# A change to a kernel

A Trainium2 kernel in raw Bass. Each change is traced through the code before it is run; then its result is given, and at the end why.

## The inputs

From the reference program:

~~~python
kernel_name = 'mk_recurrent_d2_jaxref_r4_f5de78'
~~~

The reference program's inputs, by name, type and shape:

~~~text
L0_attn_x: float32 [8, 512, 256]
L0_attn_w_qkv: float32 [768, 256]
L0_attn_w_swiglu: float32 [512, 256]
L0_attn_w_out: float32 [256, 256]
L0_ffn_router_w1: float32 [256, 128]
L0_ffn_router_w2: float32 [128, 16]
L0_ffn_w1: float32 [16, 256, 512]
L0_ffn_w2: float32 [16, 256, 512]
L0_ffn_w3: float32 [16, 512, 256]
L1_attn_ln_scale: float32 [256]
L1_attn_ln_bias: float32 [256]
L1_attn_wq: float32 [256, 256]
L1_attn_wk: float32 [256, 256]
L1_attn_wv: float32 [256, 256]
L1_ffn_Wr: float32 [256, 8]
L1_ffn_rb: float32 [8]
L1_ffn_W1: float32 [8, 256, 512]
L1_ffn_W2: float32 [8, 512, 256]
L1_ffn_W3: float32 [8, 256, 512]
L1_ffn_Ws1: float32 [256, 512]
L1_ffn_Ws2: float32 [512, 256]
L1_ffn_Ws3: float32 [256, 512]
~~~

## The kernel

This version passes the check below. Parts that the changes do not touch are left out, as marked.

~~~python
import numpy as np
import concourse.bass as bass
from concourse import mybir
from contextlib import ExitStack
F32 = mybir.dt.float32
F32R = mybir.dt.float32r
I32 = mybir.dt.int32
U32 = mybir.dt.uint32
ALU = mybir.AluOpType
ACT = mybir.ActivationFunctionType
AX = mybir.AxisListType
P = 128
NB, S, D = 8, 512, 256
NTOK = NB * S
T = S // P
DC = D // P
NT = NTOK // P
RH = 128
E0, FF, CAP = 16, 512, 64
FC = FF // P
E1, TOP = 8, 2
GS = 256
NG = ((NTOK * TOP + E1 * (GS - 1)) // GS + 1) // 2 * 2
NX = NG * GS // S
NH, HD = 16, 16
QH = 4
NQ = NH // QH
ROW = D + 2
LN_EPS, LN1_EPS, RMS_EPS, CUM_EPS = 1e-5, 1e-6, 1.1920929e-07, 1e-6
def at(ap, i):
    names = "abcdef"[: len(ap.shape) - 1]
    inner = " ".join(names[1:])
    return ap[bass.ds(i, 1)].rearrange(f"o {names[0]} {inner} -> (o {names[0]}) {inner}")
# ... lines 34 to 41 left out
        self.eng, self.sem, self.per_turn, self.base, self.n = eng, sem, per_turn, turn * per_turn, 0
# ... lines 43 to 49 left out
class Room:
    def __init__(self, nc, ctx, tag):
        self.nc, self.ctx, self.tag = nc, ctx, tag
    def sb(self, name, shape, dt=F32):
        return self.ctx.enter_context(self.nc.sbuf_tensor(self.tag + name, list(shape), dt))
    def banks(self, n):
        return [self.ctx.enter_context(self.nc.psum_tensor(f"{self.tag}bank{i}", [P, 512], F32)) for i in range(n)]
    def sem(self, name):
        return self.ctx.enter_context(self.nc.semaphore(self.tag + name))
# ... lines 59 to 71 left out
def choose_tokens(nc, R, k):
    sb, sem = R.sb, R.sem
# ... lines 74 to 79 left out
    rows, share = sb("rows", [P, 2, CAP]), sb("share", [P, 2, CAP])
# ... lines 81 to 83 left out
    with nc.Block() as block:
        @block.gpsimd
        def _(pool):
            nc.gpsimd.iota(row0[:], pattern=[[0, 1]], base=0, channel_multiplier=1).then_inc(row0_done, 1)
        @block.tensor
        def _(pe):
            for t in range(T):
                ins = nc.tensor.transpose(B[0][:, t * P:(t + 1) * P], k.logits[:, t].rearrange("p b e -> p (b e)"), k.ident[:])
            ins.then_inc(lgT, 1)
            pe.wait_ge(listed, 1)
            nc.tensor.transpose(B[1][:, 0:P], rows[:].rearrange("p a c -> p (a c)"), k.ident[:])
            nc.tensor.transpose(B[2][:, 0:P], share[:].rearrange("p a c -> p (a c)"), k.ident[:]).then_inc(listedT, 1)
        @block.scalar
        def _(act):
            act.wait_ge(nm, 1)
            nc.scalar.activation(ex[:], B[0][:], ACT.Exp, bias=neg_max[:], accum_out=total[:]).then_inc(exp_done, 1)
        @block.vector
        def _(dve):
# ... lines 102 to 140 left out
def layer0_norm(nc, R, k, m, x_b, xn_b, f_b, w):
    sb, sem = R.sb, R.sem
# ... lines 143 to 146 left out
    hT = sb("hT", [P, 2, S])
# ... lines 148 to 151 left out
    with nc.Block() as block:
        @block.sync
        def _(sp):
            def load_x(n):
                sp.wait_ge(x_in[n % 2], 16 * (n // 2))
                sp.dma_start(x[n][:], at(x_b, n)).then_inc(x_in[n % 2], 16)
            load_x(0)
            load_x(1)
            sp.dma_start(rw1[:], w["rw1"]).then_inc(r_in, 16)
            sp.dma_start(rw2[:], w["rw2"]).then_inc(r_in, 16)
            sp.dma_start(m.wqkv[:], w["wqkv"]).then_inc(m.w_in, 16)
            for n in range(NB):
                if n + 2 < NB:
                    load_x(n + 2)
                sp.wait_ge(xn_done, n + 1)
                sp.dma_start(at(xn_b, n), xn[n % 2][:]).then_inc(xn_out[n % 2], 16)
            sp.dma_start(m.wout[:], w["wout"]).then_inc(m.w_in, 16)
            for c in range(NB):
                sp.dma_start(at(f_b, c), k.pad[:, :, 0:D]).then_inc(m.zeroed, 16)
            for u in range(2):
                sp.wait_ge(xn_out[u], 16 * NB // 2)
        @block.tensor
        def _(pe):
            def transpose_x(n):
                u = n % 2
                pe.wait_ge(xn_done, n + 1)
                if n >= 2:
                    pe.wait_ge(xT_sb, n - 1)
                for ch in range(DC):
                    for t in range(T):
                        ins = nc.tensor.transpose(B[2 * u + ch][:, t * P:(t + 1) * P], xn[u][:, t, ch * P:(ch + 1) * P], k.ident[:])
                ins.then_inc(xT_ps, 1)
            def hidden(n):
                pe.wait_ge(xT_sb, n + 1)
                if n >= 2:
                    pe.wait_ge(h_sb, n - 1)
                for ch in range(DC):
                    ins = nc.tensor.matmul(B[4 + n % 2][:], rw1[:, ch, :], m.xnT[:, n, ch, :], start=ch == 0, stop=ch == DC - 1)
                ins.then_inc(h_ps, 1)
            def logits(n):
                pe.wait_ge(h_sb, n + 1)
                if n >= 2:
                    pe.wait_ge(lg_sb, n - 1)
                for t in range(T):
                    ins = nc.tensor.matmul(B[6 + n % 2][:, t * E0:(t + 1) * E0], hT[:, n % 2, t * P:(t + 1) * P], rw2[:], start=True, stop=True)
                ins.then_inc(lg_ps, 1)
            transpose_x(0)
            pe.wait_ge(r_in, 2 * 16)
            for n in range(NB):
                if n + 1 < NB:
                    transpose_x(n + 1)
                hidden(n)
                if n:
                    logits(n - 1)
            logits(NB - 1)
        @block.scalar
        def _(act):
            for n in range(NB):
                act.wait_ge(xT_ps, n + 1)
                for ch in range(DC):
                    ins = nc.scalar.activation(m.xnT[:, n, ch, :], B[2 * (n % 2) + ch][:], ACT.Copy)
                ins.then_inc(xT_sb, 1)
                act.wait_ge(h_ps, n + 1)
                if n >= 2:
                    act.wait_ge(lg_ps, n - 1)
                nc.scalar.activation(hT[:, n % 2, :], B[4 + n % 2][:], ACT.Silu).then_inc(h_sb, 1)
        @block.gpsimd
        def _(pool):
            own = Steps(pool, r_done, 7, 0)
            own.step(nc.gpsimd.memset(m.half[:], -0.5))
            own.wait()
            for n in range(NB):
                pool.wait_ge(veps_done, n + 1)
                nc.gpsimd.tensor_tensor(rstd[:, n, :], veps[:, n, :], m.half[:, 0:T], ALU.pow).then_inc(rstd_done, 1)
            flat_rstd = rstd[:].rearrange("p b t -> p (b t)")
            flat_var = mv[:, :, :, 1].rearrange("p b t -> p (b t)")
            pool.wait_ge(rstd_done, NB)
            own.step(nc.gpsimd.tensor_tensor(small[:, 0, :], flat_rstd, flat_rstd, ALU.mult))
            own.wait()
            own.step(nc.gpsimd.tensor_tensor(small[:, 1, :], small[:, 0, :], flat_var, ALU.mult))
            own.wait()
            land(pool, k)
            own.step(nc.gpsimd.tensor_scalar(small[:, 2, :], small[:, 1, :], RMS_EPS, None, ALU.add))
            own.wait()
            own.step(nc.gpsimd.tensor_tensor(m.r2[:], small[:, 2, :], m.half[:], ALU.pow))
            own.wait()
            own.step(nc.gpsimd.tensor_tensor(m.r2sq[:], m.r2[:], m.r2[:], ALU.mult))
            own.step(nc.gpsimd.tensor_scalar(m.r2neg[:], m.r2[:], -1.0, None, ALU.mult))
            own.wait()
            own.end()
        @block.vector
        def _(dve):
            def statistics(n):
                dve.wait_ge(x_in[n % 2], 16 * (n // 2 + 1))
                dve.wait_ge(stats_done, 2 * T * n)
                land(nc.vector, k)
                for t in range(T):
                    nc.vector.bn_stats(stats[:, t, :], x[n][:, t, :]).then_inc(stats_done, 1)
                dve.wait_ge(stats_done, 2 * T * n + T)
                land(nc.vector, k)
                for t in range(T):
                    nc.vector.bn_aggr(mv[:, n, t, :], stats[:, t, :]).then_inc(stats_done, 1)
                dve.wait_ge(stats_done, 2 * T * (n + 1))
                nc.vector.tensor_scalar(veps[:, n, :], mv[:, n, :, 1], LN_EPS, None, ALU.add).then_inc(veps_done, 1)
            def normalised(n):
                dve.wait_ge(rstd_done, n + 1)
                if n >= 2:
                    dve.wait_ge(xn_out[n % 2], 16 * (n // 2))
                    dve.wait_ge(xT_ps, n - 1)
                for t in range(T):
                    ins = nc.vector.tensor_scalar(xn[n % 2][:, t, :], x[n][:, t, :], mv[:, n, t, 0:1], rstd[:, n, t:t + 1], ALU.subtract, ALU.mult)
                ins.then_inc(xn_done, 1)
            def logits(n):
                dve.wait_ge(lg_ps, n + 1)
                nc.vector.tensor_copy(k.logits[:, :, n, :], B[6 + n % 2][:, 0:T * E0].rearrange("p (t e) -> p t e", e=E0)).then_inc(lg_sb, 1)
            statistics(0)
            for n in range(NB):
                if n + 1 < NB:
                    statistics(n + 1)
                normalised(n)
                if n >= 2:
                    logits(n - 2)
            logits(NB - 2)
            logits(NB - 1)
            dve.wait_ge(lg_sb, NB)
def layer0_mix_and_experts(nc, R, k, m, xn_rows, xn_b, f_rows, xs_g, none_rows, wsw_d, w1_d, w2_d, w3_d):
    sb, sem = R.sb, R.sem
    ST = NB * CAP // P
    small, ssq, scale = sb("small", [P, 4, 2 * T]), sb("ssq", [P, T, 2]), sb("scale", [P, T, 2])
    squares = sb("squares", [P, 2, D])
    qkv, wkv, sums = sb("qkv", [P, T, 3 * D]), sb("wkv", [P, T, 2 * D]), sb("sums", [P, 2, 2 * D])
# ... lines 283 to 286 left out
    raw = [sb(f"raw{i}", s) for i, s in enumerate(([P, DC, FF], [P, DC, FF], [P, FC, D]))]
    w1, w2 = [[[sb(f"{n}{u}{part}", [P, DC, FF], F32R) for part in ("hi", "lo")] for u in range(2)] for n in ("w1", "w2")]
    w3 = [sb("w3" + part, [P, FC, D], F32R) for part in ("hi", "lo")]
    xeT, heT = [[sb(n + part, s, F32R) for part in ("hi", "lo")] for n, s in (("xeT", [P, DC, S]), ("heT", [P, FC, S]))]
    h, sge, ye = sb("h", [P, 2, S]), sb("sge", [P, 2, S]), sb("ye", [P, ST, D])
    xg = [sb(f"xg{u}", [P, ST, D]) for u in range(2)]
# ... lines 293 to 297 left out
    den_steps, y_done, yT_ps, yT_hi, yT_lo = [sem(n) for n in ("den_steps", "y_done", "yT_ps", "yT_hi", "yT_lo")]
# ... lines 299 to 301 left out
    xg_in, f_out = [sem("xg_in0"), sem("xg_in1")], sem("f_out")
    xT_ps, x_hi, x_lo, up_ps, sge_done, h_done, h_hi, h_lo, ye_ps, ye_done = [
        sem(n) for n in ("xT_ps", "x_hi", "x_lo", "up_ps", "sge_done", "h_done", "h_hi", "h_lo", "ye_ps", "ye_done")]
# ... lines 305 to 317 left out
    with nc.Block() as block:
        @block.sync
        def _(sp):
            def load(i, e):
                if e:
                    sp.wait_ge(w_lo, 3 * (e - 1) + i + 1)
                elif i == 0:
                    sp.wait_ge(yT_lo, 1)
                sp.dma_start(raw[i][:], at((w1_d, w2_d, w3_d)[i], e)).then_inc(raw_in[i], 16)
            sp.dma_start(raw[0][:], wsw_d).then_inc(raw_in[0], 16)
            for i in (1, 2, 0):
                load(i, 0)
            sp.dma_start(none_rows, k.pad[:, :, 0:D]).then_inc(filled, 16)
            filling = list(range(NX))
            for kind, a, i in order:
                if kind == "turn":
                    sp.wait_ge(qkv_ps, T * (a + 1))
                    sp.wait_ge(xres_in, 16 * a)
                    sp.dma_start(k.rows[:, a], at(xn_b, a)).then_inc(xres_in, 16)
                elif kind == "up" and i == 2 and a + 1 < E0:
                    load(0, a + 1)
                    load(1, a + 1)
                elif kind == "down" and i == 0 and a + 1 < E0:
                    load(2, a + 1)
                elif kind == "down" and i == 1:
                    for _ in range(2):
                        if filling:
                            sp.dma_start(at(xs_g, filling.pop(0)), k.pad[:]).then_inc(filled, 16)
            sp.wait_ge(filled, (NX + 1) * 16)
        @block.tensor
        def _(pe):
# ... lines 349 to 433 left out
        def _(act):
# ... lines 435 to 515 left out
        def _(pool):
# ... lines 517 to 574 left out
        def _(dve):
# ... lines 576 to 615 left out
            def residual(n):
                dve.wait_ge(out_ps, n + 1)
                dve.wait_ge(xres_in, 16 * (n + 1))
                for i in range(2):
                    part = k.rows[:, n, 2 * i:2 * i + 2, :].rearrange("p t d -> p (t d)")
# ... lines 621 to 667 left out
def layer1_prepare(nc, R, k, x_b, f0_b, x1_b, xn_b, v_b, qk_d, w):
    sb, sem = R.sb, R.sem
    wq, wk, wv, wr = sb("wq", [P, DC, D]), sb("wk", [P, DC, D]), sb("wv", [P, DC, D]), sb("wr", [P, DC, E1])
    lnw, lnb, lnw_row, lnb_row = sb("lnw", [P, DC]), sb("lnb", [P, DC]), sb("lnw_row", [P, D]), sb("lnb_row", [P, D])
    x, f0, g, x1, xn, xa = [[sb(f"{n}{u}", [P, T, D]) for u in range(2)] for n in ("x", "f0", "g", "x1", "xn", "xa")]
# ... lines 673 to 676 left out
    hi, lo = sb("hi", [P, 2 * DC, S], F32R), sb("lo", [P, 2 * DC, S], F32R)
# ... lines 678 to 684 left out
        sem(n) for n in ("g_done", "sg_done", "x1_done", "stats_done", "veps_done", "rstd_done", "small_done", "ra_done", "xn_done", "xa_done", "xas_done", "xall_done",
                         "tr_ps", "tr_sb", "ring_ps", "hi_done", "ring_free", "v_set", "v_ps", "v_sb")]
    def flat(ap):
        return ap.rearrange("p t d -> p (t d)")
    def entry(n, i):
        return NE * n + i
    with nc.Block() as block:
        @block.sync
        def _(sp):
# ... lines 694 to 731 left out
        def _(pe):
# ... lines 733 to 779 left out
        def _(act):
# ... lines 781 to 815 left out
        def _(pool):
# ... lines 817 to 857 left out
        def _(dve):
# ... lines 859 to 885 left out
            def normalised(n):
                u = n % 2
                dve.wait_ge(rstd_done, n + 1)
                if n >= 2:
                    dve.wait_ge(xn_out[u], 16 * (n // 2))
                    dve.wait_ge(tr_ps, 2 * (n - 2) + 1)
                    dve.wait_ge(xa_done, n - 1)
# ... lines 893 to 895 left out
            def again(n):
# ... lines 897 to 904 left out
                ins.then_inc(xa_done, 1)
            def low(n, i):
# ... lines 907 to 909 left out
                nc.vector.tensor_tensor(lo[:, i, :], B[4 + entry(n, i) % 2][:], hi[:, i, :].bitcast(F32), ALU.subtract).then_inc(ring_free, 1)
# ... lines 911 to 948 left out
def layer1_route(nc, R, k, rb_row):
    sb, sem = R.sb, R.sem
# ... lines 951 to 964 left out
    made, rb_in, exp_in, exp_done, counted, ranks, own_sem = [sem(n) for n in ("made", "rb_in", "exp_in", "exp_done", "counted", "ranks", "dve")]
    def over(ap, shape, axis):
        return ap.unsqueeze(axis).broadcast_to(shape)
    with nc.Block() as block:
        @block.sync
        def _(sp):
            sp.dma_start(row[:], rb_row).then_inc(rb_in, 16)
        @block.gpsimd
        def _(pool):
            nc.gpsimd.iota(number[:], pattern=[[1, E1]], base=0, channel_multiplier=0).then_inc(made, 1)
            nc.gpsimd.iota(group[:], pattern=[[1, NG]], base=0, channel_multiplier=0).then_inc(made, 1)
            nc.gpsimd.tensor_tensor(strict[:], k.upper[:], k.ident[:], ALU.subtract).then_inc(made, 1)
        @block.tensor
        def _(pe):
            pe.wait_ge(counted, 1)
            flat = both[:].rearrange("p n e -> p (n e)")
            nc.tensor.matmul(B[0][:, 0:NT * E1], strict[:], flat, start=True, stop=True)
            nc.tensor.matmul(B[1][:, 0:NT * E1], k.ones[:], flat, start=True, stop=True).then_inc(ranks, 1)
        @block.scalar
        def _(act):
            act.wait_ge(exp_in, 1)
            nc.scalar.activation(ex[:], lg[:], ACT.Exp).then_inc(exp_done, 1)
        @block.vector
        def _(dve):
# ... lines 989 to 1010 left out
            v.tensor_tensor(both[:], hot[0][:], hot[1][:], ALU.add).then_inc(counted, 1)
# ... lines 1012 to 1021 left out
            for i in range(TOP):
                own.step(v.scalar_tensor_tensor(k.weight[:, i, :], ex[:, i, :], 0.5, top[:], ALU.mult, ALU.mult))
# ... lines 1024 to 1026 left out
            while step < NT:
                dst = run[turn % 2]
                own.step(v.tensor_copy(dst[:, 0:step, :], src[:, 0:step, :]))
                do(v.tensor_tensor(dst[:, step:, :], src[:, step:, :], src[:, 0:NT - step, :], ALU.add))
                src, step, turn = dst, 2 * step, turn + 1
            do(v.tensor_scalar(cnt[:], src[:, NT - 1, :], float(GS - 1), None, ALU.add))
# ... lines 1033 to 1035 left out
            do(v.tensor_tensor_scan(upto[:], ones8[:], ng[:], 0.0, ALU.mult, ALU.add))
            do(v.tensor_tensor(base[:], upto[:], ng[:], ALU.subtract))
            do(v.tensor_tensor(past[:], over(upto[:], [P, NG, E1], 1), over(groupf[:], [P, NG, E1], 2), ALU.is_le))
            do(v.tensor_reduce(owner[:], past[:], AX.X, ALU.add))
            do(v.tensor_scalar(ownerf[:], owner[:], float(E1 - 1), None, ALU.min))
            own.step(v.tensor_copy(k.owner[:], ownerf[:]))
            do(v.tensor_scalar(base[:], base[:], float(GS), None, ALU.mult))
            do(v.tensor_tensor(tmp[:], src[:], tile_total[:], ALU.subtract))
            do(v.tensor_tensor(tmp[:].rearrange("p n e -> p (n e)"), B[0][:, 0:NT * E1], tmp[:].rearrange("p n e -> p (n e)"), ALU.add))
            do(v.tensor_tensor(tmp[:], tmp[:], over(base[:], [P, NT, E1], 1), ALU.add))
            for i in range(TOP):
# ... lines 1047 to 1053 stand in the diff
    G, NU, NR = NB * NQ, 2 * T, 3
    NF, HC = NB + NX, FC // 2
    assert 2 * GS == S and NF <= G - 1
    qa = [sb(f"qa{i}", [P, 2, S], F32R) for i in range(NR)]
    ka = [sb(f"ka{i}", [P, 2, S], F32R) for i in range(NR)]
    va = [sb(f"va{i}", [P, T, QH * 2 * HD]) for i in range(NR)]
    prob = [sb(f"prob{i}", [P, QH, S]) for i in range(2)]
# ... lines 1061 to 1071 stand in the diff
    p1_ps, mx_done, mT_ps, mh_done, ml_done, s_ps, p_done, pv_ps, oT_sb, oT_ps, den_done, o_done, xa_done = [
        sem(n) for n in ("p1_ps", "mx_done", "mT_ps", "mh_done", "ml_done", "s_ps", "p_done", "pv_ps", "oT_sb", "oT_ps", "den_done", "o_done", "xa_done")]
    rows_out, marked, fs_out = sem("rows_out"), sem("marked"), sem("fs_out")
# ... lines 1075 to 1080 stand in the diff
        return 2 * (e - NB) + s + 1 if e >= NB else 0
    def place(v):
        return (v + 1) % 2
    def used(v):
        return NB + (v - 1) // 2, (v - 1) % 2
    NW = weights(NF - 1, 1) + 1
# ... lines 1087 to 1091 left out
    with nc.Block() as block:
        @block.sync
        def _(sp):
            def load_qk(g):
                b, q = divmod(g, NQ)
                if g >= NR:
                    sp.wait_ge(s_ps, 2 * NU * (g - NR + 1))
                for s in range(2):
                    for r, l in enumerate((0, 0, 1)):
                        sp.dma_start(qa[g % NR][HALF * s + r * HD:HALF * s + (r + 1) * HD].bitcast(F32), qk_v[l][0][q][s][b]).then_inc(q_in[g % NR], 16)
                sp.wait_ge(k_set, 2 * min(g + 1, NR))
                for s in range(2):
                    for r, l in enumerate((0, 1, 0)):
                        sp.dma_start(ka[g % NR][HALF * s + r * HD:HALF * s + (r + 1) * HD].bitcast(F32), qk_v[l][1][q][s][b]).then_inc(q_in[g % NR], 16)
            def load_v(g):
# ... lines 1107 to 1110 left out
                sp.dma_start(va[g % NR][:], v_v[q][b]).then_inc(v_in, 16)
# ... lines 1112 to 1118 left out
            def load_w(i, v):
                if v:
                    owner = sp.value_load(k.owner[0:1, bass.ds(v - 1, 1)], min_val=0, max_val=E1 - 1)
                    sp.wait_ge(w31_lo if i < 2 else w2_lo, 2 * (v - 1) + i + 1 if i < 2 else v)
                    sp.dma_start(raw[i][:], at(own[i], owner)).then_inc((w31_in, w31_in, w2_in)[i], 16)
                else:
                    sp.dma_start(raw[i][:], shared[i]).then_inc((w31_in, w31_in, w2_in)[i], 16)
            def load_x(e):
                sp.wait_ge(xT_ps, e)
                sp.wait_ge(rows_out, min(e, NB) * TOP * T * 16)
                if e < NB:
                    sp.dma_start(xg[:, :, 0:D], at(xn_b, e)).then_inc(xg_in, 16)
                else:
                    sp.wait_ge(marks_set, e - NB)
                    sp.dma_start(xg[:], at(xs_g, e - NB)).then_inc(xg_in, 16)
            def store(e, i):
                if 0 <= e < NB:
                    sp.wait_ge(y_done, 2 * e + i + 1)
                    sp.dma_start(at(fs_b, e)[:, 2 * i:2 * i + 2, :], y[:, 2 * i:2 * i + 2, :]).then_inc(fs_out, 16)
# ... lines 1138 to 1146 left out
            for g in range(G):
                e = g
                if g + 2 < G:
                    load_qk(g + 2)
                store(e - 2, 1)
                if group(e + 1):
                    load_x(e + 1)
# ... lines 1154 to 1177 stand in the diff
                pool.wait_ge(xg_in, 16 * (b + 1))
                nc.gpsimd.tensor_copy(xg[:].bitcast(I32)[:, :, D], k.token[:, b * T:(b + 1) * T]).then_inc(marked, 1)
                for i in range(TOP):
                    if i:
                        pool.wait_ge(rows_out, (TOP * b + i) * T * 16)
                    nc.gpsimd.tensor_copy(xg[:, :, D + 1], k.weight[:, i, b * T:(b + 1) * T]).then_inc(marked, 1)
                    pool.wait_ge(marked, (TOP + 1) * b + i + 2)
                    land(pool, k)
                    for t in range(T):
                        nc.gpsimd.indirect_dma_start(xs_rows, bass.IndirectOffsetOnAxis(k.slot1[:, b, i, t:t + 1], 0), xg[:, t, :], None).then_inc(rows_out, 16)
            def add_o(g):
                b, q = divmod(g, NQ)
                pool.wait_ge(o_done, g + 1)
                part = k.rows[:, b, :, q * QH * HD:(q + 1) * QH * HD]
                nc.gpsimd.tensor_tensor(part, part, o[:, g % 2], ALU.add).then_inc(xa_done, 1)
            def marks(x):
                pool.wait_ge(xg_in, 16 * (NB + x + 1))
                if x >= 4:
                    pool.wait_ge(f_out, 16 * T * (x - 3))
                    pool.wait_ge(y_done, 2 * (NB + x - 3))
                land(pool, k)
                nc.gpsimd.tensor_copy(token[x % 4][:], xg[:].bitcast(U32)[:, :, D])
                nc.gpsimd.tensor_copy(weight[x % 4][:], xg[:, :, D + 1]).then_inc(marks_set, 1)
            def low_w(i, v):
                pool.wait_ge(w31_hi, 2 * v + i + 1)
                dst = (w3, w1)[i][place(v)]
                nc.gpsimd.tensor_tensor(dst[1][:], raw[i][:], dst[0][:].bitcast(F32), ALU.subtract).then_inc(w31_lo, 1)
            def combine(x, i):
                pool.wait_ge(f_out, 16 * (T * x + 2 * i))
                pool.wait_ge(marks_set, x + 1)
                pool.wait_ge(y_done, 2 * (NB + x) + i + 1)
                land(pool, k)
                for t in (2 * i, 2 * i + 1):
                    nc.gpsimd.indirect_dma_start(f_rows, bass.IndirectOffsetOnAxis(token[x % 4][:, t:t + 1], 0), y[:, t, :], None,
                                                 compute_op=ALU.add).then_inc(f_out, 16)
# ... lines 1213 to 1215 left out
            for g in range(G + 2):
# ... lines 1217 to 1229 left out
                if NB <= e - 1 < NF:
                    if e - 1 == NB:
                        pool.wait_ge(fs_out, 2 * NB * 16)
# ... lines 1233 to 1237 left out
            pool.wait_ge(f_out, 16 * T * NX)
            pool.wait_ge(xa_done, G)
        @block.tensor
        def _(pe):
            def maxima(g, m):
# ... lines 1243 to 1249 left out
                pe.wait_ge(x_lo, min(max(g - (m < 5), 1), NF))
                for s in range(2):
                    rows = slice(HALF * s, HALF * s + K1)
                    nc.tensor.matmul(M[:, s, :], qa[q][rows, p, t * P:(t + 1) * P], ka[q][rows, p, :], start=True, stop=True).then_inc(p1_ps, 1)
# ... lines 1254 to 1259 left out
            def scores(g, u):
# ... lines 1261 to 1265 left out
                for s in range(2):
                    rows = slice(HALF * s, HALF * s + KR)
                    nc.tensor.matmul(S2[:, s, :], ka[q][rows, p, j * P:(j + 1) * P], qa[q][rows, p, :], start=True, stop=True).then_inc(s_ps, 1)
            def weigh(g, j):
                if j == 0:
                    pe.wait_ge(v_in, 16 * (g + 1))
                    pe.wait_ge(o_done, g)
                    pe.wait_ge(ml_done, min(g + 2, G))
                pe.wait_ge(p_done, NU * g + 2 * (j + 1))
                for h_ in range(QH):
                    rows = slice(32 * h_, 32 * h_ + 32)
# ... lines 1277 to 1284 left out
            def transpose_x(e):
                pe.wait_ge(xg_in, 16 * (e + 1))
                pe.wait_ge(mx_done, min(NU * (e + 1) + 5, NU * G) if e else 0)
# ... lines 1288 to 1291 left out
            def up(bank, w, e, c):
                v = weights(e, c // HC)
                fs, rows = chunk(c)
# ... lines 1295 to 1298 left out
            def up_gate(e, c):
# ... lines 1300 to 1305 left out
                up(GATE, w3, e, c).then_inc(gate_ps, 1)
            def up_value(e, c):
                if c or e:
                    pe.wait_ge(h_done, FC * e + c)
                up(VALUE, w1, e, c).then_inc(up_ps, 1)
            def down(e, t):
# ... lines 1312 to 1314 left out
                if t % 2 == 0:
                    pe.wait_ge(w2_lo, v + 1)
                    if e or t:
                        pe.wait_ge(y_done, 2 * e + t // 2)
# ... lines 1319 to 1321 left out
                if t % 2:
                    ins.then_inc(y_ps, 1)
# ... lines 1324 to 1381 left out
        def _(act):
            def exps(g, u):
# ... lines 1384 to 1387 left out
                nc.scalar.activation(prob[j % 2][:, 2 * p:2 * p + 2, :], S2[:], ACT.Exp, scale=float(D) ** -0.5).then_inc(p_done, 1)
# ... lines 1389 to 1392 left out
            def tanh(e, f):
                act.wait_ge(gate_ps, FC * e + f + 1)
                act.wait_ge(h_done, FC * e + f)
                nc.scalar.activation(tg[:], GATE[:], ACT.Tanh, scale=0.5).then_inc(tg_done, 1)
            def high_h(e, f):
                act.wait_ge(h_done, FC * e + f + 1)
                if f == 0 and e >= 2:
                    act.wait_ge(y_ps, 2 * (e - 1))
                nc.scalar.activation(hT[e % 2][0][:, *chunk(f)], pair(h[:]), ACT.Copy).then_inc(h_hi, 1)
            def high_x(e):
                act.wait_ge(xT_ps, e + 1)
                act.wait_ge(up_ps, FC * e)
                for c in range(DC):
                    nc.scalar.activation(xT[0][:, c, :], M[:, c, :], ACT.Copy).then_inc(x_hi, 1)
            def high_w(i, v):
                act.wait_ge((w31_in, w31_in, w2_in)[i], 16 * (2 * (v + 1) if i < 2 else v + 1))
                if v >= 2:
# ... lines 1410 to 1415 stand in the diff
                act.wait_ge(fs_out, 16 * min(2 * e + i, 2 * NB))
                if x >= 0:
                    act.wait_ge(marks_set, x + 1)
                if x > 0:
                    act.wait_ge(f_out, 16 * (T * (x - 1) + 2 * (i + 1)))
                for t in (2 * i, 2 * i + 1):
                    scale = weight[x % 4][:, t:t + 1] if x >= 0 else 0.5
                    ins = nc.scalar.activation(y[:, t, :], YB[:, (t % 2) * D:(t % 2 + 1) * D], ACT.Copy, scale=scale)
                ins.then_inc(y_done, 1)
            high_w(0, 0)
            high_w(1, 0)
            high_x(0)
# ... lines 1428 to 1433 stand in the diff
                    weighted(e - 2, 1)
                if group(e):
# ... lines 1436 to 1441 stand in the diff
                if group(e):
# ... lines 1443 to 1448 stand in the diff
                if NB <= e - 1 < NF:
# ... lines 1450 to 1470 stand in the diff
                if fresh:
# ... lines 1472 to 1480 stand in the diff
            def maxima(g, m):
                if g >= G:
                    return
                p, t = divmod(m, T)
                if m == 0 and g >= 2:
# ... lines 1486 to 1488 left out
            def split_max(g):
                if g >= G:
# ... lines 1491 to 1496 left out
            def divide(g):
# ... lines 1498 to 1501 left out
                if g >= 2:
                    dve.wait_ge(xa_done, g - 1)
                nc.vector.tensor_tensor(o[:, g % 2].rearrange("p t (h d) -> p (t h) d", d=HD), v[:, :, 0:HD],
                                        den[:].unsqueeze(2).broadcast_to([P, T * QH, HD]), ALU.mult).then_inc(o_done, 1)
            def hidden(e, f):
                dve.wait_ge(tg_done, FC * e + f + 1)
                nc.vector.scalar_tensor_tensor(tg[:], tg[:], 1.0, GATE[:], ALU.add, ALU.mult).then_inc(act_done, 1)
                dve.wait_ge(up_ps, FC * e + f + 1)
                dve.wait_ge(act_done, FC * e + f + 1)
                dve.wait_ge(h_lo, FC * e + f)
                nc.vector.tensor_tensor(h[:], VALUE[:], tg[:], ALU.mult).then_inc(h_done, 1)
            def low_h(e, f):
                dve.wait_ge(h_hi, FC * e + f + 1)
                nc.vector.tensor_tensor(hT[e % 2][1][:, *chunk(f)], pair(h[:]), hT[e % 2][0][:, *chunk(f)].bitcast(F32), ALU.subtract).then_inc(h_lo, 1)
            def low_x(e):
                for c in range(DC):
                    dve.wait_ge(x_hi, DC * e + c + 1)
                    ins = nc.vector.tensor_tensor(xT[1][:, c, :], M[:, c, :], xT[0][:, c, :].bitcast(F32), ALU.subtract)
                ins.then_inc(x_lo, 1)
# ... lines 1521 to 1526 stand in the diff
            low_x(0)
            for m in range(NU):
                maxima(0, m)
            split_max(0)
            for m in range(5):
                maxima(1, m)
            for g in range(G):
# ... lines 1534 to 1551 left out
                if NB <= e - 1 < NF:
# ... lines 1553 to 1560 left out
                maxima(g + 2, 4)
                if group(e):
                    hidden(e, 3)
                if group(e + 1):
                    low_x(e + 1)
                if group(e):
# ... lines 1567 to 1617 stand in the diff
    k.ident, k.ones, k.upper = R.sb("ident", [P, P]), R.sb("ones", [P, P]), R.sb("upper", [P, P])
    k.pad, k.token = R.sb("pad", [P, T, ROW]), R.sb("token", [P, NT], I32)
    k.logits = R.sb("logits", [P, T, NB, E0])
    k.slot_row, k.slot_share = R.sb("slot_row", [P, E0, NB * CAP // P], U32), R.sb("slot_share", [P, E0, NB * CAP // P])
    k.weight, k.slot1, k.owner = R.sb("weight", [P, TOP, NT]), R.sb("slot1", [P, NB, TOP, T], U32), R.sb("owner", [P, NG], I32)
    k.logits1 = R.sb("logits1", [P, NB, T, E1])
    k.made = made = R.sem("made")
    with nc.Block() as block:
        @block.gpsimd
        def _(pool):
            nc.gpsimd.memset(k.ones[:], 1.0).then_inc(made, 1)
            nc.gpsimd.memset(k.ident[:], 0.0).then_inc(made, 1)
            pool.wait_ge(made, 2)
            nc.gpsimd.affine_select(out=k.ident[:], in_=k.ident[:], compare_op=ALU.not_equal, fill=1.0,
                                    base=0, pattern=[[-1, P]], channel_multiplier=1).then_inc(made, 1)
            nc.gpsimd.affine_select(out=k.upper[:], in_=k.ones[:], compare_op=ALU.is_ge, fill=0.0,
                                    base=0, pattern=[[1, P]], channel_multiplier=-1).then_inc(made, 1)
            nc.gpsimd.iota(k.token[:], pattern=[[P, NT]], base=0, channel_multiplier=1).then_inc(made, 1)
            nc.gpsimd.memset(k.pad[:], 0.0).then_inc(made, 1)
            pool.wait_ge(made, 6)
            nc.gpsimd.iota(k.pad[:].bitcast(I32)[:, :, D:D + 1], pattern=[[P, T], [0, 1]], base=NTOK, channel_multiplier=1).then_inc(made, 1)
            pool.wait_ge(made, 7)
def build(nc, a, out, phases=9):
    def scratch(name, shape, dt=F32):
        return nc.dram_tensor(name, list(shape), dt).ap()
    def tiled(ap, t=T):
        return ap.rearrange("(b t p) d -> b p t d", t=t, p=P)
# ... lines 1645 to 1648 left out
    fs1, x1 = scratch("fs1", [NTOK + S, D]), scratch("x1", [NTOK, D])
    xn1, v1 = scratch("xn1", [NTOK, D]), scratch("v1", [NTOK, NH * 2 * HD])
    qk1 = scratch("qk1", [4 * DC, P, NTOK])
    xs = scratch("xs", [NG * GS, ROW])
    k = Constants()
    with ExitStack() as whole:
        constants(nc, Room(nc, whole, "c_"), k)
        k.rows = Room(nc, whole, "x_").sb("rows", [P, NB, T, D])
        with ExitStack() as stage:
            m = Constants()
            R = Room(nc, stage, "m0_")
            m.wqkv, m.wout = R.sb("wqkv", [P, DC, 3 * D]), R.sb("wout", [P, DC, D])
            m.xnT = k.rows[:].rearrange("p b (c h) d -> p b c (h d)", c=DC)
            m.r2, m.r2sq, m.r2neg, m.half = [R.sb(n, [P, NT]) for n in ("r2", "r2sq", "r2neg", "half")]
            m.w_in, m.zeroed = R.sem("w_in"), R.sem("zeroed")
            w = {n: chunked(a[full]) for n, full in (("wqkv", "w_qkv"), ("wsw", "w_swiglu"), ("wout", "w_out"), ("rw1", "router_w1"))}
            w["rw2"] = a["router_w2"]
            with ExitStack() as ctx:
                layer0_norm(nc, Room(nc, ctx, "n0_"), k, m, tiled(x), tiled(xn0), tiled(f0), w)
            with ExitStack() as ctx:
                choose_tokens(nc, Room(nc, ctx, "ct_"), k)
            with ExitStack() as ctx:
                layer0_mix_and_experts(nc, Room(nc, ctx, "e0_"), k, m, xn0, tiled(xn0), f0, tiled(xs), at(tiled(fs1), NB), w["wsw"],
                                       *(a[n].rearrange("e (c p) f -> e p c f", p=P) for n in ("w1", "w2", "w3")))
        if phases < 3:
# ... lines 1674 to 1678 left out
        with ExitStack() as ctx:
            layer1_prepare(nc, Room(nc, ctx, "p1_"), k, tiled(x), tiled(f0), tiled(x1), tiled(xn1), tiled(v1),
                           [qk1[i].rearrange("p (b s) -> b p s", s=S) for i in range(4 * DC)], weights)
        if phases < 4:
            return
        parts = qk1.rearrange("(l a c) p n -> l a (c p) n", l=2, a=2)
        qk_v = [[[[parts[l, i, q * QH * HD:(q + 1) * QH * HD].rearrange("(p s d) (b n) -> s b d p n", s=2, d=HD, n=S)[s] for s in range(2)] for q in range(NQ)]
                 for i in range(2)] for l in range(2)]
# ... lines 1687 to 1707 stand in the diff
    full = {n.split("_", 2)[2]: v for n, v in inputs.items()}
    arrays = {n: np.ascontiguousarray(full[n]) for n in _NAMES}
    for n in ("w_qkv", "w_swiglu", "w_out"):
        arrays[n] = np.ascontiguousarray(np.asarray(full[n]).T)
    return arrays
# ... lines 1713 to 1722 left out
~~~

## The check

Each version is built for the chip and then run in the instruction-level simulator with its race detector on. The run must end, and the outputs must be finite and agree with the reference within bounds. A version can fail by a data race, a semaphore race, a deadlock, NaN or inf, wrong values, a read of memory that it has not written, or a refusal by the build. The simulator fills memory that was never written with NaN and refuses most reads of bytes that still belong to an earlier tile. The race detector takes semaphore waits and drains, with what follows from them, as order. Queue order serves between TensorE's matmuls and transposes, except in the row-tile case below; on another engine it does not order a compute instruction's write after an earlier compute instruction's read, whatever the distance. It also counts as data races, when nothing orders them, two engines on one PSUM bank and 32-partition quadrant, reads included; two matmuls from different row tiles of one tiling mode into one bank and quadrant; and two Pool instructions in which different Q7 cores both read or both write the same 16 partitions, the cores being counted from each operand's start partition. A wait on an engine's compute instruction covers its earlier compute instructions. Most reads of SBUF or PSUM bytes last written under another tensor's name are refused, padding included.

## Change 1, to the kernel above

~~~diff
--- before.py
+++ after.py
@@ -1047,7 +1047,7 @@
                 do(v.tensor_tensor(hot[i][:], hot[i][:], tmp[:], ALU.mult))
                 do(v.tensor_reduce(slot[:], hot[i][:], AX.X, ALU.add))
                 do(v.tensor_copy(k.slot1[:, :, i, :], slot[:].rearrange("p (b t) -> p b t", t=T)))
-def layer1_attend_and_feed(nc, R, k, qk_v, v_v, xn_b, xs_rows, xs_g, f_rows, fs_b, x1_b, own, shared):
+def layer1_attend_and_feed(nc, R, k, qk_v, v_v, xn_b, xs_rows, xs_g, f_rows, fs_b, x1_b, out_b, own, shared):
     sb, sem = R.sb, R.sem
     HALF, K1 = 64, 3 * HD
     KR = K1 + 2
@@ -1061,11 +1061,18 @@
     neg_max = sb("neg_max", [P, 2, 2, 2 * T])
     mh, ml = sb("mh", [QH * T, P], F32R), sb("ml", [QH * T, P], F32R)
     oT, den, o = sb("oT", [P, S]), sb("den", [P, T * QH]), sb("o", [P, 2, T, QH * HD])
-    raw, w3, w1, w2 = k.raw, k.w3, k.w1, k.w2
+    raw = [sb(f"raw{i}", s) for i, s in enumerate(([P, DC, FF], [P, DC, FF], [P, FC, D]))]
+    w3, w1, w2 = [[[sb(f"{n}{u}{part}", s, F32R) for part in ("hi", "lo")] for u in range(2)]
+                  for n, s in (("w3", [P, DC, FF]), ("w1", [P, DC, FF]), ("w2", [P, FC, D]))]
     xT = [sb("xT" + part, [P, DC, S], F32R) for part in ("hi", "lo")]
     hT = [[sb(f"hT{u}{part}", [P, FC, S], F32R) for part in ("hi", "lo")] for u in range(2)]
     tg, h, xg, y = sb("tg", [P, S]), sb("h", [P, S]), sb("xg", [P, T, ROW]), sb("y", [P, T, D])
     token, weight = [sb(f"token{u}", [P, T], U32) for u in range(4)], [sb(f"weight{u}", [P, T]) for u in range(4)]
+    free = [tile[:].rearrange("p a f -> p (a f)").bitcast(F32) for tile in (*w3[0], *w1[0], *w2[0], *w3[1], *w1[1], *w2[1], *xT)]
+    free += [hT[0][i][:, 2 * a:2 * a + 2, :].rearrange("p a s -> p (a s)").bitcast(F32) for i in range(2) for a in range(2)]
+    x1, fs = free[:NB], free[NB:2 * NB]
+    th, sums = [raw[i][:].rearrange("p a f -> p (a f)") for i in range(2)], [raw[2][:].rearrange("p a (h d) -> p (a h) d", d=D), xg[:, :, 0:D], y[:]]
+    AHEAD = 3
     M, S2 = [R.ctx.enter_context(nc.psum_tensor(R.tag + n, [P, 2, 512], F32)) for n in ("max_bank", "score_bank")]
     OB, YB, GATE, VALUE = R.banks(4)
     q_in, v_in, m_in, k_set = [sem(f"q_in{i}") for i in range(NR)], sem("v_in"), sem("m_in"), sem("k_set")
@@ -1075,6 +1082,11 @@
     w31_in, w2_in, xg_in, f_out, marks_set = [sem(n) for n in ("w31_in", "w2_in", "xg_in", "f_out", "marks_set")]
     xT_ps, x_hi, x_lo, w31_hi, w2_hi, w31_lo, w2_lo, gate_ps, up_ps, tg_done, act_done, h_done, h_hi, h_lo, y_ps, y_done = [
         sem(n) for n in ("xT_ps", "x_hi", "x_lo", "w31_hi", "w2_hi", "w31_lo", "w2_lo", "gate_ps", "up_ps", "tg_done", "act_done", "h_done", "h_hi", "h_lo", "y_ps", "y_done")]
+    fs_in, x1_in, th_done, fin_done, sum_done, out_done = [sem(f"fs_in{i}") for i in range(AHEAD)], *(sem(n) for n in ("x1_in", "th_done", "fin_done", "sum_done")), [sem(f"out_done{i}") for i in range(3)]
+    def flat(ap):
+        return ap.rearrange("p t d -> p (t d)")
+    def tiles(ap):
+        return ap.rearrange("p (t d) -> p t d", d=D)
     def group(e):
         return 0 <= e < NF
     def weights(e, s):
@@ -1154,24 +1166,33 @@
                 if NB <= e + 1 < NF:
                     load_w(0, weights(e + 1, 0))
                     load_w(1, weights(e + 1, 0))
+                if e == NF + 1:
+                    sp.wait_ge(up_ps, FC * NF)
+                    sp.wait_ge(y_ps, 2 * NF)
+                    for b in range(NB):
+                        sp.dma_start(tiles(x1[b]), at(x1_b, b)).then_inc(x1_in, 16)
                 if g + 2 < G:
                     load_v(g + 2)
                 if NB <= e < NF:
                     load_w(2, weights(e, 0))
                 if g + 1 < G:
                     max_rows(g + 1)
+                if e == NF + 1:
+                    sp.wait_ge(f_out, 16 * T * NX)
+                    for b in range(NB):
+                        sp.wait_ge(fs_in[b % AHEAD], 16 * (b // AHEAD))
+                        sp.dma_start(tiles(fs[b]), at(fs_b, b)).then_inc(fs_in[b % AHEAD], 16)
                 store(e - 1, 0)
                 if NB <= e + 1 < NF:
                     load_w(0, weights(e + 1, 1))
                     load_w(1, weights(e + 1, 1))
                 if NB <= e < NF:
                     load_w(2, weights(e, 1))
-            sp.wait_ge(fs_out, 2 * NB * 16)
-            sp.wait_ge(up_ps, FC * NF)
-            sp.wait_ge(y_ps, 2 * NF)
             for b in range(NB):
-                sp.dma_start(k.x1[b], at(x1_b, b)).then_inc(k.x1_in, 16)
-            sp.wait_ge(k.x1_in, NB * 16)
+                sp.wait_ge(sum_done, b + 1)
+                sp.dma_start(at(out_b, b), sums[b % 3]).then_inc(out_done[b % 3], 16)
+            for i in range(3):
+                sp.wait_ge(out_done[i], 16 * ((NB - 1 - i) // 3 + 1))
         @block.gpsimd
         def _(pool):
             def scatter_rows(b):
@@ -1410,6 +1431,12 @@
                     e, s = used(v - 2) if v > 2 else (NB - 1, 1)
                     act.wait_ge((up_ps, up_ps, y_ps)[i], FC * e + HC * (s + 1) if i < 2 else 2 * e + s + 1)
                 nc.scalar.activation((w3, w1, w2)[i][place(v)][0][:], raw[i][:], ACT.Copy).then_inc((w31_hi, w31_hi, w2_hi)[i], 1)
+            def half_tanh(b):
+                act.wait_ge(fs_in[b % AHEAD], 16 * (b // AHEAD + 1))
+                act.wait_ge(y_ps, 2 * NF)
+                if b >= 2:
+                    act.wait_ge(sum_done, b - 1)
+                nc.scalar.activation(th[b % 2], fs[b], ACT.Tanh, scale=0.5).then_inc(th_done, 1)
             def weighted(e, i):
                 x = e - NB
                 act.wait_ge(y_ps, 2 * e + i + 1)
@@ -1428,6 +1455,7 @@
             for g in range(G):
                 e = g
                 fresh = NB <= e < NF
+                final = g == G - 2
                 coming = NB <= e + 1 < NF
                 exps(g, 0)
                 if group(e - 2):
@@ -1436,6 +1464,8 @@
                     tanh(e, 0)
                 if fresh:
                     high_w(0, weights(e, 1))
+                if final:
+                    half_tanh(1)
                 exps(g, 1)
                 if g:
                     copy_o(g - 1)
@@ -1443,6 +1473,8 @@
                     high_h(e, 0)
                 if fresh:
                     high_w(1, weights(e, 1))
+                if final:
+                    half_tanh(2)
                 exps(g, 2)
                 if e == 0:
                     high_w(2, 0)
@@ -1450,21 +1482,29 @@
                     high_w(2, weights(e - 1, 1))
                 if group(e):
                     tanh(e, 1)
+                if final:
+                    half_tanh(3)
                 exps(g, 3)
                 if group(e):
                     high_h(e, 1)
                 if group(e - 1):
                     weighted(e - 1, 0)
+                if final:
+                    half_tanh(4)
                 exps(g, 4)
                 if group(e):
                     tanh(e, 2)
                 if coming:
                     high_w(0, weights(e + 1, 0))
+                if final:
+                    half_tanh(5)
                 exps(g, 5)
                 if group(e):
                     high_h(e, 2)
                 if coming:
                     high_w(1, weights(e + 1, 0))
+                if final:
+                    half_tanh(6)
                 exps(g, 6)
                 if group(e):
                     tanh(e, 3)
@@ -1472,9 +1512,13 @@
                     high_w(2, weights(e, 0))
                 if group(e + 1):
                     high_x(e + 1)
+                if final:
+                    half_tanh(7)
                 exps(g, 7)
                 if group(e):
                     high_h(e, 3)
+                if e == NF + 1:
+                    half_tanh(0)
             copy_o(G - 1)
         @block.vector
         def _(dve):
@@ -1521,6 +1565,17 @@
             def low_w2(v):
                 dve.wait_ge(w2_hi, v + 1)
                 nc.vector.tensor_tensor(w2[place(v)][1][:], raw[2][:], w2[place(v)][0][:].bitcast(F32), ALU.subtract).then_inc(w2_lo, 1)
+            def last(b):
+                dve.wait_ge(th_done, b + 1)
+                nc.vector.scalar_tensor_tensor(th[b % 2], th[b % 2], 1.0, fs[b], ALU.add, ALU.mult).then_inc(fin_done, 1)
+                dve.wait_ge(fin_done, 2 * b + 1)
+                dve.wait_ge(xa_done, NQ * (b + 1))
+                nc.vector.scalar_tensor_tensor(th[b % 2], th[b % 2], 0.5, flat(k.rows[:, b]), ALU.mult, ALU.mult).then_inc(fin_done, 1)
+                dve.wait_ge(fin_done, 2 * b + 2)
+                dve.wait_ge(x1_in, 16 * NB)
+                if b >= 3:
+                    dve.wait_ge(out_done[b % 3], 16 * (b // 3))
+                nc.vector.tensor_tensor(sums[b % 3], tiles(th[b % 2]), tiles(x1[b]), ALU.add).then_inc(sum_done, 1)
             for i in range(NR):
                 for s in range(2):
                     nc.vector.memset(ka[i][HALF * s + 32:HALF * s + 64].bitcast(F32), 1.0).then_inc(k_set, 1)
@@ -1567,51 +1622,14 @@
                     low_h(e, 3)
                 if NB <= e < NF:
                     low_w2(weights(e, 0))
+                if g == G - 2:
+                    for b in range(4):
+                        last(b)
+                if g == G - 1:
+                    for b in range(4, NB - 1):
+                        last(b)
             divide(G - 1)
-def finish(nc, R, k, fs_b, out_b):
-    sb, sem = R.sb, R.sem
-    fs = [sb(f"fs{b}", [P, T, D]) for b in range(NB)]
-    AHEAD = 4
-    g, s2, y = [[sb(f"{n}{u}", [P, T, D]) for u in range(2)] for n in ("g", "s2", "y")]
-    in_ = [sem(f"in{i}") for i in range(AHEAD)]
-    g_done, s2_done, y_done = [sem(n) for n in ("g_done", "s2_done", "y_done")]
-    y_out = [sem("y_out0"), sem("y_out1")]
-    def flat(ap):
-        return ap.rearrange("p t d -> p (t d)")
-    with nc.Block() as block:
-        @block.sync
-        def _(sp):
-            def load(b):
-                sp.wait_ge(in_[b % AHEAD], 16 * (b // AHEAD))
-                sp.dma_start(fs[b][:], at(fs_b, b)).then_inc(in_[b % AHEAD], 16)
-            for b in range(AHEAD):
-                load(b)
-            for b in range(NB):
-                if b + AHEAD < NB:
-                    load(b + AHEAD)
-                sp.wait_ge(y_done, b + 1)
-                sp.dma_start(at(out_b, b), y[b % 2][:]).then_inc(y_out[b % 2], 16)
-            for u in range(2):
-                sp.wait_ge(y_out[u], 16 * NB // 2)
-        @block.scalar
-        def _(act):
-            for b in range(NB):
-                act.wait_ge(in_[b % AHEAD], 16 * (b // AHEAD + 1))
-                if b >= 2:
-                    act.wait_ge(s2_done, b - 1)
-                nc.scalar.activation(g[b % 2][:], fs[b][:], ACT.Silu).then_inc(g_done, 1)
-        @block.vector
-        def _(dve):
-            for b in range(NB):
-                u = b % 2
-                dve.wait_ge(g_done, b + 1)
-                if b >= 2:
-                    dve.wait_ge(y_done, b - 1)
-                nc.vector.tensor_tensor(flat(s2[u][:]), flat(k.rows[:, b]), flat(g[u][:]), ALU.mult).then_inc(s2_done, 1)
-                dve.wait_ge(s2_done, b + 1)
-                if b >= 2:
-                    dve.wait_ge(y_out[u], 16 * (b // 2))
-                nc.vector.tensor_tensor(flat(y[u][:]), flat(s2[u][:]), flat(k.x1[b]), ALU.add).then_inc(y_done, 1)
+            last(NB - 1)
 class Constants:
     pass
 def constants(nc, R, k):
@@ -1687,21 +1705,9 @@
         v_v = [tiled(v1[:, q * QH * 2 * HD:(q + 1) * QH * 2 * HD]) for q in range(NQ)]
         with ExitStack() as ctx:
             layer1_route(nc, Room(nc, ctx, "r1_"), k, a["rb"].partition_broadcast(P))
-        late = Room(nc, whole, "late_")
-        k.raw = [late.sb(f"raw{i}", s) for i, s in enumerate(([P, DC, FF], [P, DC, FF], [P, FC, D]))]
-        k.w3, k.w1, k.w2 = [[[late.sb(f"{n}{u}{part}", s, F32R) for part in ("hi", "lo")] for u in range(2)]
-                            for n, s in (("w3", [P, DC, FF]), ("w1", [P, DC, FF]), ("w2", [P, FC, D]))]
-        k.x1_in = late.sem("x1_in")
-        u = 0
-        flat = [k.raw[0][:], k.raw[1][:], k.raw[2][:], *(part[:].bitcast(F32) for part in (*k.w3[u], *k.w1[u], k.w2[u][0]))]
-        k.x1 = [ap.rearrange("p a f -> p (a f)").rearrange("p (t d) -> p t d", d=D) for ap in flat]
         with ExitStack() as ctx:
-            layer1_attend_and_feed(nc, Room(nc, ctx, "a1_"), k, qk_v, v_v, tiled(xn1), xs, tiled(xs), fs1, tiled(fs1[0:NTOK]), tiled(x1),
+            layer1_attend_and_feed(nc, Room(nc, ctx, "a1_"), k, qk_v, v_v, tiled(xn1), xs, tiled(xs), fs1, tiled(fs1[0:NTOK]), tiled(x1), tiled(out.rearrange("b s d -> (b s) d")),
                                    [a[n].rearrange("e (c p) f -> e p c f", p=P) for n in ("W3", "W1", "W2")], [weights[n] for n in ("Ws3", "Ws1", "Ws2")])
-        if phases < 5:
-            return
-        with ExitStack() as ctx:
-            finish(nc, Room(nc, ctx, "f_"), k, tiled(fs1[0:NTOK]), tiled(out.rearrange("b s d -> (b s) d")))
 _NAMES = ["x", "w_qkv", "w_swiglu", "w_out", "router_w1", "router_w2", "w1", "w2", "w3", "ln_scale", "ln_bias", "wq", "wk", "wv",
           "Wr", "rb", "W1", "W2", "W3", "Ws1", "Ws2", "Ws3"]
 def layout(inputs):
~~~

### Trace

1. The hunks, in order.
- The signature of `layer1_attend_and_feed` gains `out_b`.
- `raw`, `w3`, `w1` and `w2` become tensors of this room. Views `free`, `x1`, `fs`, `th` and `sums` lie over them and over `xT`, `hT[0]`, `xg` and `y`.
- New semaphores: `fs_in` x3, `x1_in`, `th_done`, `fin_done`, `sum_done`, `out_done` x3. New helpers: `flat`, `tiles`.
- SP: x1 loads and fs loads at e == NF+1; output stores at the tail.
- ACT: `half_tanh(0)` at the end of g = NF+1, `half_tanh(1..7)` in g = G-2.
- DVE: `last(0..3)` at the end of g = G-2, `last(4..6)` at the end of g = G-1, `last(7)` after `divide(G-1)`.
- `finish`, the `late_` room and their waits go, and the call passes `out`.

2. Constants. NG = (10232//256 + 1)//2*2 = 40 and NX = 20. G = 8*4 = 32 and NF = 28, so NF+1 = 29 and G-2 = 30. NU = 8.

3. Views. `free` holds 6 + 6 + 2 + 4 = 18 views of 1024 fp32 each. `x1` takes w3[0], w1[0], w2[0] and w3[1], each hi and lo. `fs` takes w1[1], w2[1] and xT, each hi and lo, plus both halves of hT[0][0]. `th` is raw[0] and raw[1]; `sums` is raw[2], xg[:, :, 0:D] and y. These sets are disjoint. Each view keeps its tensor's name, and DMAs write x1 and fs before they are read. The weight tensors moved between rooms that were live together, so space does not grow.

4. Are weights still being read when SP loads x1 over them? SP waits `up_ps` >= 112 and `y_ps` >= 56, so every up and down matmul has finished. PE waited on `w2_lo` before the down matmuls. The waits of `up` on `w31_lo` and `x_lo` fall in lines left out. On the printed lines the x1 load is ordered after the down matmuls, and `maxima` shows PE waiting on `x_lo` up to NF. Nothing printed leaves a reader open.

5. Does SP block something at g = 29? Chunk 27's last down feeds `weighted(27, 1)`, which ACT runs after `exps(29, 0)`. The data for g = 29 was loaded earlier: `max_rows(29)` ran in SP's g = 28 and v(29) in g = 27. The wait on `f_out` >= 16*4*20 = 1280 comes after `max_rows(30)`. It needs the final combine, which needs `y_done` = 56 from `weighted(27, 1)`. No printed link returns to SP's later work.

6. fs data in DRAM. Pool waits `fs_out` >= 256 before the combines begin, and 1280 on `f_out` covers every accumulate. The fs loads therefore read finished rows. The Trainium skill says that the full DMA increment means the data has landed. Each `fs_in[i]` has one load in flight: b = 3 waits 16, b = 6 waits 32.

7. Overwrites of y, xg and raw. `th_done` follows `fs_in`, which follows `f_out` = 1280, so the accumulates reading y are done. xg was read by the transposes and by `marks`, whose `marks_set` ACT awaits before `weighted`. Those closed before the final combine.

8. Arithmetic. `last` forms (tanh(fs/2)+1)*fs, then times 0.5 times rows, then adds x1. That equals silu(fs)*rows + x1, the removed formula. All operands are fp32 in SBUF. Sums slot b%3 waits `out_done[b%3]` >= 16*(b//3): b = 3 waits 16, b = 6 waits 32. SP stores b as soon as `sum_done` reaches b+1, and it is past its loop by then.

9. Is the ring of two `th` slots paced so that ACT and DVE can both advance? `half_tanh(b)` for b >= 2 runs `act.wait_ge(sum_done, b - 1)`. Each `last(b)` gives one `sum_done`.
- b = 0 (end of g = 29) and b = 1 (before `exps(30, 1)`): no wait on `sum_done`.
- b = 2, before `exps(30, 2)`: needs 1, from `last(0)`.
- b = 3, 4, 5: need 2, 3, 4, from `last(1)`, `last(2)`, `last(3)`.
- b = 6, before `exps(30, 6)`: needs 5, from `last(4)`.
- b = 7, before `exps(30, 7)`: needs 6, from `last(5)`.

10. Can DVE reach `last(0)` while ACT waits at b = 2? `copy_o(29)` stands after `exps(30, 1)` and before `half_tanh(2)`, so `divide(29)` can be fed. The body of DVE's g = 30 is partly left out, but `maxima(32, ...)` returns at once. Suppose it gets there: `last(0..3)` then runs and `sum_done` reaches 4. `half_tanh(5)` passes and `exps(30, 5)` issues.

11. Where is `last(4)` issued? Only under `if g == G - 1`, at the end of the body of g = 31. The one divide after the loop is `divide(G - 1)`, so `divide(30)` lies inside the loop, ahead of that final block. DVE must therefore complete `divide(30)` before `last(4)`.

12. What does `divide(30)` need? It normalises the attention output of g = 30. `weigh(30, 3)` does `pe.wait_ge(p_done, NU * g + 2 * (j + 1))` = 248, the count of `exps(30, 7)`. The output then passes through `copy_o(30)`, which ACT issues in g = 31 after `exps(31, 1)`. All of these stand behind `half_tanh(6)` in ACT's queue. The Trainium skill, on the engine queues, calls ScalarE and VectorE strict FIFO, so neither engine can pass its blocked instruction.

13. The circle: ACT at `half_tanh(6)` waits `sum_done` >= 5. That is `last(4)`, behind `divide(30)` on DVE. That needs `oT` of g = 30, hence `exps(30, 6)` and `exps(30, 7)`, both behind `half_tanh(6)`. `sum_done` has no other incrementer; SP only waits on it. Could the missing DVE lines break the circle? They would have to leave `divide(30)` out of the loop, yet only `divide(31)` follows it and Pool needs `xa_done` = 32. The circle stands.

14. Weighing. Operands, views, DRAM ordering and the formula show no fault in the printed lines. The stall at `half_tanh(6)` holds on every schedule, since it rests on program order and semaphore counts. If the unseen part of g = 30 already holds DVE, the stall only comes earlier, at b = 2. The forecast is a hang with `sum_done` at 4 and ACT waiting for 5.

Verdict before the run: it deadlocks (chance of passing: 6 in 100).

### Result

The version deadlocked.

~~~text
DeadlockException: Deadlock detected!
simulate(): machine quiescent with 12 timeline(s) still parked — deadlock:
  Core 0: ACT waits for DVE, DVE waits for PE, PE waits for ACT.
  Core 0: ACT is stuck at I-21307 (Activation, kernel.py:1439): a1_sum_done (Sem252) is 0 and must be >= 1. DVE I-23324 (TensorTensor, kernel.py:1578) would add 1, but comes 7 instructions after I-23313, where DVE is stuck; 7 more instructions would add to it.
  Core 0: DVE is stuck at I-23313 (EventSemaphore, just before kernel.py:1538): a1_mT_ps (Sem211) is 31 and must be >= 32. PE I-19146 (Matmult, kernel.py:1280) would add 1, but comes 3 instructions after I-19142, where PE is stuck.
  Core 0: PE is stuck at I-19142 (Matmult, kernel.py:1289): a1_p_done (Sem215) is 242 and must be >= 243. ACT I-21310 (Activation, kernel.py:1409) would add 1, but comes 2 instructions after I-21307, where ACT is stuck; 13 more instructions would add to it.
  Core 0: PL is stuck at I-11630 (TensorTensor, kernel.py:1213): a1_o_done (Sem220) is 30 and mus
~~~

## Trying a fix

Step 14's earlier stall, at b = 2, is the one reported. ACT sits in `half_tanh(2)`: `sum_done` is 0 and must be 1. That comes from `last(0)`, at the end of DVE's g = 30. DVE still waits there for `mT_ps` 32, likely in `split_max(31)`; PE would add it after its scores, which want `p_done` 243 = 8*30 + 3. `exps(30, 2)` gives that, behind `half_tanh(2)`. The message's Pool line is cut. `final = g == G - 2` set this off; step 13's circle at b = 6 is the same slip. The repair must put every `half_tanh` that waits on `sum_done` after the attention work that DVE needs first. Moving them to g = G-1 does so; `last(2)` and later must then follow `divide(30)`, lest DVE wait ahead of it.

~~~diff
--- before.py
+++ after.py
@@ -1456,5 +1456,5 @@
                 e = g
                 fresh = NB <= e < NF
-                final = g == G - 2
+                final = g == G - 1
                 coming = NB <= e + 1 < NF
                 exps(g, 0)
@@ -1624,8 +1624,8 @@
                     low_w2(weights(e, 0))
                 if g == G - 2:
-                    for b in range(4):
+                    for b in range(2):
                         last(b)
                 if g == G - 1:
-                    for b in range(4, NB - 1):
+                    for b in range(2, NB - 1):
                         last(b)
             divide(G - 1)
~~~

`last(0)` and `last(1)` need only `half_tanh(0)` and `half_tanh(1)`, the latter behind `exps(31, 0)`. They release `half_tanh(2)` and `half_tanh(3)`. `half_tanh(4)` needs `last(2)`, after `divide(30)`, whose `copy_o(30)` already ran after `exps(31, 1)`; each later one needs the sum two before it. The main risk is PE's unseen order in g = 31, or a race over the reused tiles that the deadlock hid. Nothing printed shows either fault, so a pass is likely. Chance of passing: 85 in 100.

The patched version passed the check.

The run confirms that the circle is gone and that the reused tiles raise no race; the patched version was not run on a chip. The patch cures the fault. It gives up the tanh work during g = 30, and moves `half_tanh(1)`, which has no `sum_done` wait, needlessly. "`last(2)` and later must then follow `divide(30)`" is unproven: `last(2)` needs `half_tanh(2)`, and that needs, of the sums, only `last(0)`. "The repair must put every `half_tanh`" later is too strong: issuing `last(0)` on DVE ahead of its wait for `mT_ps` 32 would also break the reported circle (not run). The waits for `mT_ps` 32 and `p_done` 243 stand in left-out lines; the message gives both. The place of `divide(30)` is inferred, as the lines that call it are left out.

## Why change 1 failed

A wait placed in an in-order queue holds back all that stands behind it, so the awaited increment must not depend on that work. The rule is in the code's waits plus the Trainium skill's strict FIFO queues for ScalarE and VectorE, and its program order for TensorE's matmuls. Before the change the closing work stood in `finish`, a block of its own after attention. By that rule a chip would hang too (not run).

The trace in hindsight. The forecast of a hang was right, but the circle it settled on was a later one. Step 9 listed the deciding waits, and step 13 had the mechanism: a `half_tanh` wait holds back `exps` that DVE needs before its `last`. Step 10 is where it strayed: "Suppose it gets there" passed over DVE's left-out g = 30 lines, and DVE does not get there. Step 14's "`sum_done` at 4 and ACT waiting for 5" is false: the message has 0, needing 1. So is its claim that the stall at `half_tanh(6)` "holds on every schedule", since ACT stops at `half_tanh(2)`. Its fallback, "the stall only comes earlier, at b = 2", matches the message. The `half_tanh(6)` circle through `divide(30)` was never reached. In the patched version `half_tanh(6)` stands in g = 31, behind `exps(31, 5)`.

To carry over. When work with a cross-engine wait is threaded between the steps of an existing pipeline, check for each insertion that the awaited increment does not depend on steps queued behind it on the same engine, starting with the first insertion that waits.
